# A change to a kernel

A Trainium2 kernel in Tile. Each change is traced through the code before it is run; then its result is given, and at the end why.

## The reference

~~~python
import numpy as np
import jax
import jax.numpy as jnp
def _softmax(x, axis=-1):
    return jax.nn.softmax(x, axis=axis)
def _gelu(x):
    return jax.nn.gelu(x, approximate=True)
def _silu(x):
    return jax.nn.silu(x)
def _sigmoid(x):
    return jax.nn.sigmoid(x)
def _layernorm(x, axis=-1, eps=1e-05):
    m = jnp.mean(x, axis=axis, keepdims=True)
    v = jnp.var(x, axis=axis, keepdims=True)
    return (x - m) / jnp.sqrt(v + eps)
def _scatter_add(tgt, idx, src, axis=0):
    return tgt.at[idx].add(src)
def _segment_sum(src, seg, n):
    return jax.ops.segment_sum(src, seg, n)
kernel_name = 'mk_adaln_ffn_d1_seqx_r2_f89b1b'
def setup_inputs(seed: int=0):
    np.random.seed(seed)
    _w = jnp.asarray
    def _rec_inputs():
        import jax
        import jax.numpy as jnp
        _rk = jax.random.key(seed)
        x = -7.109e-05 + 0.9999 * jax.random.normal(jax.random.fold_in(_rk, 1), (8, 1024, 512), jnp.float32)
        _lenS = 1024 - jax.random.randint(jax.random.fold_in(_rk, 7), (8,), 0, max(1, 1024 // 4) + 1, jnp.int32)
        _lenS2 = 1024 - jax.random.randint(jax.random.fold_in(_rk, 8), (8,), 0, max(1, 1024 // 4) + 1, jnp.int32)
        cond_512 = 0.0061147 + 1.02565 * jax.random.normal(jax.random.fold_in(_rk, 11), (8, 256), jnp.float32)
        return (x, cond_512)
    x, cond_512 = _rec_inputs()
    def _L0_cond_setup():
        import jax, jax.numpy as jnp
        import numpy as np
        W_DIM = 256
        CLAMP = 256.0
        key = jax.random.key(seed)
        ks = jax.random.split(key, 6)
        B, L, C = (8, 4096, 512)
        return {'x': jax.random.normal(ks[0], (B, L, C), dtype=jnp.float32), 'w': jax.random.normal(ks[1], (B, W_DIM), dtype=jnp.float32), 'weight': jax.random.normal(ks[2], (C, C), dtype=jnp.float32), 'bias': jax.random.normal(ks[3], (C,), dtype=jnp.float32), 'affine_w': jax.random.normal(ks[4], (C, W_DIM), dtype=jnp.float32), 'affine_b': jnp.ones((C,), dtype=jnp.float32)}
    _L0_cond_all = _L0_cond_setup()
    _L0_cond_in = {k: v for k, v in _L0_cond_all.items() if k in ('weight', 'bias', 'affine_w', 'affine_b')}
    del _L0_cond_all
    def _L0_ffn_setup():
        import jax, jax.numpy as jnp
        import numpy as np
        B, T, C = (1, 2048, 512)
        E, K = (64, 8)
        G, TG = (8, 4)
        H, HS = (256, 1024)
        STD = 0.02
        def _route(xf, router_w, e_bias):
            S = xf.shape[0]
            scores = jax.nn.sigmoid(xf @ router_w.T)
            sb = scores + e_bias
            epg = E // G
            grp = jax.lax.top_k(sb.reshape(S, G, epg), K // TG)[0].sum(-1)
            gidx = jax.lax.top_k(grp, TG)[1]
            gmask = jnp.zeros((S, G), bool).at[jnp.arange(S)[:, None], gidx].set(True)
            emask = jnp.repeat(gmask, epg, axis=1)
            masked = jnp.where(emask, sb, -jnp.inf)
            topk_idx = jax.lax.top_k(masked, K)[1]
            w = jnp.take_along_axis(scores, topk_idx, axis=1)
            w = w / (w.sum(-1, keepdims=True) + 1e-20)
            return (topk_idx, w)
        key = jax.random.key(seed)
        ks = jax.random.split(key, 9)
        return {'x': jax.random.normal(ks[0], (B, T, C), jnp.float32), 'router_w': jax.random.normal(ks[1], (E, C), jnp.float32) * C ** (-0.5), 'e_bias': jnp.zeros((E,), jnp.float32), 'gate_w': jax.random.normal(ks[2], (E, C, H), jnp.float32) * STD, 'up_w': jax.random.normal(ks[3], (E, C, H), jnp.float32) * STD, 'down_w': jax.random.normal(ks[4], (E, H, C), jnp.float32) * STD, 'sh_gate_w': jax.random.normal(ks[5], (C, HS), jnp.float32) * STD, 'sh_up_w': jax.random.normal(ks[6], (C, HS), jnp.float32) * STD, 'sh_down_w': jax.random.normal(ks[7], (HS, C), jnp.float32) * STD}
    _L0_ffn_all = _L0_ffn_setup()
    _L0_ffn_in = {k: v for k, v in _L0_ffn_all.items() if k in ('router_w', 'e_bias', 'gate_w', 'up_w', 'down_w', 'sh_gate_w', 'sh_up_w', 'sh_down_w')}
    del _L0_ffn_all
    return {'x': x, 'cond_512': cond_512, 'L0_cond_weight': _L0_cond_in['weight'], 'L0_cond_bias': _L0_cond_in['bias'], 'L0_cond_affine_w': _L0_cond_in['affine_w'], 'L0_cond_affine_b': _L0_cond_in['affine_b'], 'L0_ffn_router_w': _L0_ffn_in['router_w'], 'L0_ffn_e_bias': _L0_ffn_in['e_bias'], 'L0_ffn_gate_w': _L0_ffn_in['gate_w'], 'L0_ffn_up_w': _L0_ffn_in['up_w'], 'L0_ffn_down_w': _L0_ffn_in['down_w'], 'L0_ffn_sh_gate_w': _L0_ffn_in['sh_gate_w'], 'L0_ffn_sh_up_w': _L0_ffn_in['sh_up_w'], 'L0_ffn_sh_down_w': _L0_ffn_in['sh_down_w']}
def reference(x, cond_512, L0_cond_weight, L0_cond_bias, L0_cond_affine_w, L0_cond_affine_b, L0_ffn_router_w, L0_ffn_e_bias, L0_ffn_gate_w, L0_ffn_up_w, L0_ffn_down_w, L0_ffn_sh_gate_w, L0_ffn_sh_up_w, L0_ffn_sh_down_w):
    import jax
    import jax.numpy as jnp
    def _L0_cond_ref(x, w, weight, bias, affine_w, affine_b):
        import jax, jax.numpy as jnp
        import numpy as np
        W_DIM = 256
        CLAMP = 256.0
        B, L, C = x.shape
        gain = 1.0 / np.sqrt(W_DIM).astype(np.float32)
        styles = w @ (affine_w * gain).T + affine_b
        ws = weight[None, :, :] * styles[:, None, :]
        dcoefs = jax.lax.rsqrt(jnp.sum(ws * ws, axis=2) + 1e-08)
        xm = x * styles[:, None, :]
        y = jnp.einsum('blc,oc->blo', xm, weight)
        y = y * dcoefs[:, None, :]
        y = jnp.clip(y + bias, -CLAMP, CLAMP)
        return y
    def _L0_ffn_ref(x, router_w, e_bias, gate_w, up_w, down_w, sh_gate_w, sh_up_w, sh_down_w):
        import jax, jax.numpy as jnp
        import numpy as np
        B, T, C = (1, 2048, 512)
        E, K = (64, 8)
        G, TG = (8, 4)
        H, HS = (256, 1024)
        STD = 0.02
        def _route(xf, router_w, e_bias):
            S = xf.shape[0]
            scores = jax.nn.sigmoid(xf @ router_w.T)
            sb = scores + e_bias
            epg = E // G
            grp = jax.lax.top_k(sb.reshape(S, G, epg), K // TG)[0].sum(-1)
            gidx = jax.lax.top_k(grp, TG)[1]
            gmask = jnp.zeros((S, G), bool).at[jnp.arange(S)[:, None], gidx].set(True)
            emask = jnp.repeat(gmask, epg, axis=1)
            masked = jnp.where(emask, sb, -jnp.inf)
            topk_idx = jax.lax.top_k(masked, K)[1]
            w = jnp.take_along_axis(scores, topk_idx, axis=1)
            w = w / (w.sum(-1, keepdims=True) + 1e-20)
            return (topk_idx, w)
        Bq, Tq, Cq = x.shape
        xf = x.reshape(Bq * Tq, Cq)
        shared = jax.nn.silu(xf @ sh_gate_w) * (xf @ sh_up_w) @ sh_down_w
        topk_idx, w = _route(xf, router_w, e_bias)
        fe = topk_idx.reshape(-1)
        order = jnp.argsort(fe, stable=True)
        tok = order // K
        sorted_x = xf[tok]
        group_sizes = jnp.bincount(fe, length=E).astype(jnp.int32)
        g = jax.lax.ragged_dot(sorted_x, gate_w, group_sizes)
        u = jax.lax.ragged_dot(sorted_x, up_w, group_sizes)
        h = jax.nn.silu(g) * u
        o = jax.lax.ragged_dot(h, down_w, group_sizes)
        o = o * w.reshape(-1)[order][:, None]
        routed = jnp.zeros_like(xf).at[tok].add(o)
        return (shared + routed).reshape(Bq, Tq, Cq)
    x = x + _L0_ffn_ref(_L0_cond_ref(x, cond_512, L0_cond_weight, L0_cond_bias, L0_cond_affine_w, L0_cond_affine_b), L0_ffn_router_w, L0_ffn_e_bias, L0_ffn_gate_w, L0_ffn_up_w, L0_ffn_down_w, L0_ffn_sh_gate_w, L0_ffn_sh_up_w, L0_ffn_sh_down_w)
    return x
_drawn_inputs = setup_inputs
def setup_inputs(seed=0):
    import zlib
    import numpy as np
    out = dict(_drawn_inputs(seed))
    spreads = {'L0_cond_affine_b': (1.0, 0.6), 'L0_ffn_e_bias': (0.0, 1.361)}
    factors = {'L0_ffn_router_w': 3.278}
    for name, (base, spread) in spreads.items():
        noise = np.random.default_rng([zlib.crc32(name.encode()), seed]).standard_normal(out[name].shape)
        drawn = base * np.exp(spread * noise) if base else spread * noise
        out[name] = jnp.asarray(drawn.astype(out[name].dtype))
    for name, factor in factors.items():
        out[name] = (out[name] * factor).astype(out[name].dtype)
    return out
~~~

## The kernel

This version passes the check below. Parts that the changes do not touch are left out, as marked.

~~~python
from contextlib import ExitStack
import numpy as np
import concourse.bacc as bacc
import concourse.bass as bass
import concourse.tile as tile
from concourse import mybir
from concourse._compat import with_exitstack
from concourse.bass_utils import run_bass_kernel_spmd
F32 = mybir.dt.float32
F32R = mybir.dt.float32r
I32 = mybir.dt.int32
AF = mybir.ActivationFunctionType
# ... lines 13 to 15 left out
PSUM = bass.MemoryType.PSUM
IOA = bass.IndirectOffsetOnAxis
P = 128
B, L, C = 8, 1024, 512
N = B * L
WD = 256
E, K, H, HS = 64, 8, 256, 1024
G, EPG, TG = 8, 8, 4
TT = 512
NT = N // TT
# ... lines 26 to 51 stand in the diff
    nc = tc.nc
    V, S, PE, GP, SP = nc.vector, nc.scalar, nc.tensor, nc.gpsimd, nc.sync
    def sub(o, a, b):
        V.tensor_tensor(o, a, b, ALU.subtract)
    def split(hi, lo, src):
        S.copy(hi, src)
        sub(lo, src, hi.bitcast(F32))
    y_d = nc.dram_tensor("y_d", [N + NTRASH, C], F32).ap()
    yT_d = nc.dram_tensor("yT_d", [NT, P, KC * TT], F32).ap()
    tab_d = nc.dram_tensor("tab_d", [P * NSB, 2], I32).ap()
    pp = ctx.enter_context(tc.tile_pool(name="pp", bufs=1, reuse_waits="tile"))
    cs = pp.tile([P, C_END], F32, name="cs")
    ident = cs[:, C_ID:C_ID + P]
    ones = cs[:, C_ONE:C_ONE + P]
    idr = pp.tile([P, P], F32R, name="idr")
    tokw = pp.tile([P, NSB, 2], I32, name="tokw")
    iexp = pp.tile([1, NE], I32, name="iexp")
# ... lines 69 to 75 stand in the diff
    hp = dctx.enter_context(tc.tile_pool(name="hp", bufs=2, reuse_waits="tile"))
    psg = dctx.enter_context(tc.tile_pool(name="psg", bufs=3, space=PSUM, reuse_waits="tile"))
    score = rp.tile([P, NB, E], F32, name="score")
    mask = rp.tile([P, E, NB], F32, name="mask")
    ebb = rp.tile([P, E], F32, name="ebb")
# ... lines 81 to 83 left out
    def gate_up(j, c):
        yh, yl = ys[j]
        pr = []
        for q in range(2):
            p_ = psg.tile([P, TT], F32, name="gu")
            n = 0
            for k in range(KC):
                for w_, y_ in ((guh[c], yh), (guh[c], yl), (gul[c], yh)):
                    PE.matmul(p_, lhsT=w_[:, q * KC + k], rhs=y_[k], start=n == 0, stop=n == 3 * KC - 1)
                    n += 1
            pr.append(p_)
        hb[j, c] = pr
    def hidden(j, c):
        pr = hb[j, c]
        h = hp.tile([P, TT], F32, name="h", bufs=1)
        hh = hp.tile([P, TT], F32R, name="hh")
        hl = hp.tile([P, TT], F32R, name="hl")
        S.activation(h, pr[0], AF.Silu)
        V.tensor_tensor(h, h, pr[1], ALU.mult)
# ... lines 103 to 131 left out
        V.tensor_reduce(m1, s4, axis=AX.X, op=ALU.max)
        yield 1.3
        V.tensor_tensor(e4, s4, m1.unsqueeze(2).to_broadcast([P, NG, EPG]), ALU.is_equal)
        V.tensor_reduce(cn, e4, axis=AX.X, op=ALU.add)
        yield 1.3
        V.scalar_tensor_tensor(e4, e4, -BIG, s4, ALU.mult, ALU.add)
        V.tensor_reduce(m2, e4, axis=AX.X, op=ALU.max)
# ... lines 139 to 166 left out
    with ExitStack() as actx:
        wa = actx.enter_context(tc.tile_pool(name="wa", bufs=1, reuse_waits="tile"))
        xa = actx.enter_context(tc.tile_pool(name="xa", bufs=2, reuse_waits="tile"))
        psa = actx.enter_context(tc.tile_pool(name="psa", bufs=1, space=PSUM, reuse_waits="tile"))
# ... lines 171 to 178 left out
        wv = wT.rearrange("(k p) o -> k p o", p=P)
# ... lines 180 to 199 left out
        def styles():
            ps0 = []
            for m in range(KC):
                tag = "py" if m < KC - 1 else "psm"
                ps0.append(psa.tile([P, B], F32, name="ps0", tag=tag, bufs=3 if m < KC - 1 else 1))
# ... lines 205 to 242 left out
            h = xa.tile([P, TT], F32R, name="xh", bufs=6)
            l = xa.tile([P, TT], F32R, name="xl", bufs=6)
# ... lines 245 to 249 left out
        def cond(j, m, each=lambda k: None):
# ... lines 251 to 254 left out
            yh.append(yp.tile([P, TT], F32R, name="yh"))
            yl.append(yp.tile([P, TT], F32R, name="yl"))
            py = psa.tile([P, TT], F32, name="py", bufs=3)
# ... lines 258 to 289 left out
        def rows(j, m):
# ... lines 291 to 310 left out
        with tc.manual_schedule(engines={ET.PE, ET.Activation, ET.DVE}):
            styles()
            for j in range(NT):
# ... lines 314 to 318 left out
                for m in range(KC):
                    if j == 0 and m == 0:
                        cond(0, 0, demod_sum)
                        cond(0, 1)
                        demodulation()
                    elif j or m > 1:
                        cond(j, m)
# ... lines 326 to 334 left out
                if j == 0:
                    V.tensor_copy(idr, ident)
                    split(rhl[:, :, 0], rhl[:, :, 1], rr)
                if j in GUA:
                    load_gu(GUA.index(j))
            cond_lo(NT - 1, KC - 1)
            ys[NT - 1] = st[NT - 1][1:]
            gate_up(NT - 1, 0)
            scores(NT - 2)
# ... lines 344 to 497 stand in the diff
        psb = bctx.enter_context(tc.tile_pool(name="psb", bufs=1, space=PSUM, reuse_waits="tile"))
        sbt = rctx.enter_context(tc.tile_pool(name="sbt", bufs=1, side="right", reuse_waits="tile"))
        psr = rctx.enter_context(tc.tile_pool(name="psr", bufs=1, space=PSUM, side="right", reuse_waits="tile"))
        dnh, dnl = {}, {}
        def fetch_dn(hc):
            gur["d", hc] = xb.tile([P, C], F32, name="dnr", tag="gur")
            SP.dma_start(gur["d", hc], shdn[hc * P:(hc + 1) * P])
        def load_dn(hc):
            raw = gur.pop(("d", hc))
            dnh[hc] = pools["swb"].tile([P, C], F32R, name=f"dnh{hc}")
            dnl[hc] = pools["swb"].tile([P, C], F32R, name=f"dnl{hc}")
            split(dnh[hc], dnl[hc], raw)
        def route_slots():
            for c in range(NB // NBC):
                for cost in route_mask(c):
                    yield cost
            rt = sbt.tile([P, E], F32, name="rt")
            for a in range(0, E, 16):
# ... lines 516 to 595 stand in the diff
            for i, a in enumerate(range(0, E, 8)):
                sc = rp.tile([P, 8, NB], F32, name="sc", tag="sb")
                scf = sc.rearrange("p e b -> p (e b)")
                mk = mask[:, a:a + 8]
                V.tensor_tensor_scan(scf, ones[:, 0:1].to_broadcast([P, 8 * NB]), mk.rearrange("p e b -> p (e b)"), last, ALU.mult, ALU.add)
                V.tensor_copy(car[:, i:i + 1], scf[:, 8 * NB - 1:])
                last = car[:, i:i + 1]
# ... lines 603 to 613 stand in the diff
                bl = slice(c * 8, (c + 1) * 8)
                mv = mask[:, :, bl].rearrange("p e b -> p b e")
                p8 = sbt.tile([P, 8, 8], F32, name="p8")
                for b in range(8):
                    V.max(p8[:, b], mv[:, b])
                yield 1.1
                w8 = sbt.tile([P, 8, 8], F32, name="w8")
                for k in range(K):
                    q = rp.tile([P, 8, E], F32, name="q", tag="e1")
                    V.tensor_tensor(q, mv, p8[:, :, k:k + 1].to_broadcast([P, 8, E]), ALU.is_equal)
                    V.tensor_tensor(q, q, score[:, bl], ALU.mult)
                    V.tensor_reduce(w8[:, :, k:k + 1], q, axis=AX.X, op=ALU.add)
                    yield 1.9
                ws = sbt.tile([P, 8], F32, name="ws")
                V.tensor_reduce(ws, w8, axis=AX.X, op=ALU.add)
                V.tensor_scalar(ws, ws, 1.0e-20, None, ALU.add)
                V.reciprocal(ws, ws)
                tw = twa[:, c]
                V.tensor_tensor(tw[:, :, :, 1].bitcast(F32), w8, ws.unsqueeze(2).to_broadcast([P, 8, 8]), ALU.mult)
                GP.iota(tw[:, :, :, 0], pattern=[[P, 8], [0, 8]], base=c * 8 * P, channel_multiplier=1)
                V.tensor_scalar(p8, p8, -1.0, None, ALU.add)
                si = sbt.tile([P, 8, 8], I32, name="si")
                lo = sbt.tile([P, 8, 8], I32, name="lo")
                yield 1.7
                rr_ = sbt.tile([P, 8, 8], F32, name="rr_")
                r1 = sbt.tile([P, 8, 8], F32, name="r1")
                r2 = sbt.tile([P, 8, 8], F32, name="r2")
# ... lines 641 to 647 stand in the diff
                    V.tensor_scalar(o_, rr_, gp[:, b:b + 1], gs[:, b:b + 1], ALU.is_ge, ALU.mult)
                    if b < TBITS - 1:
                        V.tensor_tensor(r1, r1, r2, ALU.max)
                V.tensor_scalar(si, si, 7, None, ALU.logical_shift_right)
                V.tensor_tensor(si, si, r1, ALU.add)
                V.scalar_tensor_tensor(ad, lo, float(NSB), si, ALU.mult, ALU.add)
                yield 1.8
                for b in range(8):
                    for k in range(K):
                        i_ = GP.indirect_dma_start(tab_d, IOA(ad[:, b, k:k + 1], 0), tw[:, b, k], None)
                        i_ = getattr(i_, "ins", i_)
                        if c or b or k:
                            tc.declare_no_dep(i_, group="slots", reason="each slot is written once")
                        tc.add_to_no_dep_group("slots", i_)
                    yield 0
# ... lines 663 to 669 stand in the diff
        def fetch_y(j, k):
            gur["y", j, k] = xb.tile([P, TT], F32, name="yr", tag="gur")
            SP.dma_start(gur["y", j, k], yT_d[j, :, k * TT:(k + 1) * TT])
        def load_y(j, k):
            yh, yl = ys.setdefault(j, ([], []))
            yh.append(yp.tile([P, TT], F32R, name="yh"))
            yl.append(yp.tile([P, TT], F32R, name="yl"))
            split(yh[k], yl[k], gur.pop(("y", j, k)))
        acc = {}
        def down(j, c):
            hh, hl = hb.pop((j, c))
            if c == 0:
                acc[j] = [psb.tile([P, C], F32, name=f"po{s}") for s in range(4)]
            for s in range(4):
                ts = slice(s * P, (s + 1) * P)
                for n, (h_, w_) in enumerate(((hh, dnh), (hh, dnl), (hl, dnh))):
                    PE.matmul(acc[j][s], lhsT=h_[:, ts], rhs=w_[c], start=c == 0 and n == 0, stop=c == HC - 1 and n == 2)
        xn = {}
        def fetch_res(j):
            for s in range(4):
                r = j * TT + s * P
                xn[s] = xb.tile([P, C], F32, name="xn", bufs=4)
                SP.dma_start(xn[s], x[r:r + P])
        def finish(j):
            for s in range(4):
                r = j * TT + s * P
                V.tensor_tensor(xn[s], xn[s], acc[j][s], ALU.add)
                SP.dma_start(out[r:r + P], xn[s])
            del acc[j]
        with tc.manual_schedule(engines={ET.PE, ET.SP, ET.Activation, ET.DVE}):
            order = [NT - 1] + list(range(NT - 1))
            steps = [(j, c) for j in order for c in range(HC)]
            todo = []
            def fetch(f, g, *a):
                f(*a)
                todo.append((g, a))
            fetch(fetch_dn, load_dn, 0)
            for i, (j, c) in enumerate(steps):
                nxt = steps[i + HC][0] if i + HC < len(steps) else None
                if i:
                    gate_up(j, c)
                now, todo[:] = todo[:], []
                if c == HC - 1:
                    for g, a in now:
# ... lines 714 to 716 left out
                if c < HC - 1:
                    for g, a in now:
                        g(*a)
                if i == len(steps) - 3:
                    assert next(rgen, None) is None
                    rctx.close()
                    c0 = cctx.enter_context(tc.tile_pool(name="c0", bufs=1, side="right", reuse_waits="tile"))
                    psc0 = cctx.enter_context(tc.tile_pool(name="psc0", bufs=1, space=PSUM, side="right", reuse_waits="tile"))
                    allot(c0, kinds, FIRST)
                    allot(psc0, pkinds, dict(pt=1))
# ... lines 727 to 735 stand in the diff
                        finish(steps[i - 1][0])
                if i + 1 < HC:
                    fetch(fetch_dn, load_dn, i + 1)
                if i + len(GUA) < HC:
                    fetch(lambda hc: fetch_gu(hc, xb, 2), load_gu, i + len(GUA))
                if nxt is not None and c >= 4:
                    for k in ((0,), (1,), (2, 3), ())[c - 4]:
                        fetch(fetch_y, load_y, nxt, k)
# ... lines 744 to 752 stand in the diff
    dctx.close()
    with cctx:
        allot(cctx.enter_context(tc.tile_pool(name="cp", bufs=1, reuse_waits="tile")), kinds, None)
        allot(cctx.enter_context(tc.tile_pool(name="psc", bufs=1, space=PSUM, reuse_waits="tile")), pkinds, None)
# ... lines 757 to 772 stand in the diff
)
def _layout(i):
    f = {k: np.asarray(v) for k, v in i.items()}
    a = {}
    x2 = f["x"].reshape(N, C)
# ... lines 778 to 781 left out
    a["vecs"] = np.stack([f["L0_cond_bias"].reshape(KC, P).T, f["L0_cond_affine_b"].reshape(KC, P).T], 1)
# ... lines 783 to 785 left out
    gu_ = lambda w: w.reshape(E, KC, 4, 32, H).transpose(0, 1, 3, 2, 4).reshape(E, P, KC * H)
    dn_ = f["L0_ffn_down_w"].reshape(E, 2, P, C).transpose(0, 2, 1, 3).reshape(E, P, 2 * C)
    a["wexp"] = np.concatenate([gu_(f["L0_ffn_gate_w"]), gu_(f["L0_ffn_up_w"]), dn_], 2)
    gu = np.stack([f["L0_ffn_sh_gate_w"], f["L0_ffn_sh_up_w"]], 0)
# ... lines 790 to 792 left out
    return {k: np.ascontiguousarray(v) for k, v in a.items()}
def kernel(**inputs):
# ... lines 795 to 797 left out
    for name, shape in _SHAPES.items():
        assert arrays[name].shape == shape, (name, arrays[name].shape)
        args.append(nc.dram_tensor(f"in_{name}", shape, F32, kind="ExternalInput").ap())
# ... lines 801 to 805 left out
~~~

## The check

Each version is built for the chip and then run in the instruction-level simulator with its race detector on. The run must end, and the outputs must be finite and agree with the reference within bounds. A version can fail by a data race, a semaphore race, a deadlock, NaN or inf, wrong values, a read of memory that it has not written, or a refusal by the build. The simulator fills memory that was never written with NaN and refuses most reads of bytes that still belong to an earlier tile. Tile gives a tile its slot at its first write; tiles of one tag take their slots in the order in which the code first writes them, while other ready work may be reordered; a deadlock over slots is found when the kernel is built.

## Change 1, to the kernel above

~~~diff
--- before.py
+++ after.py
@@ -26,26 +26,28 @@
 NB = N // P
 KC = C // P
 HC = HS // P
-IT = 256
-NU = N * K // IT
-NX = E // 2
-NSB = (NU + NX) * 2
+QT = 512
+NU = N * K // QT
+NX = E // 4
+NSB = (NU + NX) * 4
 NH = E
-NF = NU - NH // 2
-NE = NH + NF + NX
-NTRASH = 2 * P
-TBITS = 5
+NP = E
+NF = NU - NH // 4 - NP // 2
+NE = NH + NP + NF + NX
+NTRASH = 4 * P
+TBITS = 4
 GROUPS = [(b, 1 << b) for b in range(TBITS - 1, -1, -1)] + [(TBITS, 1)]
 BIG = 1.0e30
 C_ID, C_TRI, C_CUM, C_ONE, C_IOTA = 0, 128, 256, 320, 448
-C_END = C_IOTA + NH + NF + 16
+C_GRP = C_IOTA + NH + NP + NF
+C_END = C_GRP + 8
 def _consts():
     c = np.zeros((P, C_END), np.float32)
     c[:, C_ID:C_ID + P] = np.eye(P)
     c[:, C_TRI:C_TRI + P] = np.triu(np.ones((P, P)), 1)
     c[:E, C_CUM:C_CUM + E] = np.triu(np.ones((E, E)))
     c[:, C_ONE:C_ONE + P] = 1.0
-    c[:, C_IOTA:C_END] = np.concatenate([np.arange(NH), NH + 2 * np.arange(NF), 2 * np.arange(16)])[None, :]
+    c[:, C_IOTA:C_END] = np.concatenate([np.arange(NH), NH + 2 * np.arange(NP), NH + 2 * NP + 4 * np.arange(NF), 4 * np.arange(8)])[None, :]
     return c
 @with_exitstack
 def body(ctx, tc, xT, x, condT, wT, vecs, affT, rwT, ebias, wexp, shgu, shdn, cst, out):
@@ -69,7 +71,7 @@
     tbit = pp.tile([P, 8], I32, name="tbit")
     dctx = ExitStack()
     rctx, cctx = ExitStack(), ExitStack()
-    FIRST = dict(xgm=6, wgm=2, wdm=3, dh=1, dl=1, gh=1, gl=1, xh=1, xl=1)
+    FIRST = dict(xg=2, wg=2, wd=2, gh=1, gl=1, xh=1, xl=1)
     sw = rctx.enter_context(tc.tile_pool(name="sw", bufs=1, side="right", reuse_waits="tile"))
     rp = rctx.enter_context(tc.tile_pool(name="rp", bufs=1, side="right", reuse_waits="tile"))
     yp = dctx.enter_context(tc.tile_pool(name="yp", bufs=6, reuse_waits="tile"))
@@ -344,154 +346,202 @@
             hidden(NT - 1, 0)
             logits(NT - 1)
             scores(NT - 1)
-    wg = {"main": [None] * 2, "tail": [None] * 2}
-    wd = {"main": [None] * 3, "tail": [None] * 3}
-    xg = {"main": [None] * 6, "tail": [None] * 4}
-    gh, gl, xh, xl, dh, dl, hh, hl = ([None] * 3 for _ in range(8))
-    pt, pg, pu, po, hf = ([None] * 2 for _ in range(5))
-    oc = [None] * 4
+    wg, wd, xg, gh, gl, xh, xl, dh, dl, hh, hl, hf, oc, pt, po = ([None] * 2 for _ in range(15))
+    pg = [None] * 4
     kinds = [
-        (wg["main"], [P, 2048], F32, "wgm"), (wd["main"], [P, 1024], F32, "wdm"), (xg["main"], [P, C], F32R, "xgm"),
-        (gh, [P, 2048], F32R, "gh"), (gl, [P, 2048], F32R, "gl"), (xh, [P, KC, IT], F32R, "xh"), (xl, [P, KC, IT], F32R, "xl"),
-        (dh, [P, 1024], F32R, "dh"), (dl, [P, 1024], F32R, "dl"), (hh, [P, 2, IT], F32R, "hh"), (hl, [P, 2, IT], F32R, "hl"),
-        (hf, [P, 2, IT], F32, "hf"), (oc, [P, C], F32, "oc"),
-        (wg["tail"], [P, 2048], F32, "wgt"), (wd["tail"], [P, 1024], F32, "wdt"), (xg["tail"], [P, C], F32R, "xgt"),
+        (wg, [P, 2048], F32, "wg"), (wd, [P, 1024], F32, "wd"), (xg, [P, 4, C], F32R, "xg"),
+        (gh, [P, 2048], F32R, "gh"), (gl, [P, 2048], F32R, "gl"), (xh, [P, KC, QT], F32R, "xh"), (xl, [P, KC, QT], F32R, "xl"),
+        (dh, [P, 1024], F32R, "dh"), (dl, [P, 1024], F32R, "dl"), (hh, [P, 2, QT], F32R, "hh"), (hl, [P, 2, QT], F32R, "hl"),
+        (hf, [P, QT], F32, "hf"), (oc, [P, 4, C], F32, "oc"),
     ]
-    pkinds = [
-        (pt, [P, KC, P], F32R, "pt"), (pg, [P, 2, IT], F32, "pg"), (pu, [P, 2, IT], F32, "pu"), (po, [P, C], F32, "po"),
-    ]
+    pkinds = [(pt, [P, KC, P], F32R, "pt"), (pg, [P, QT], F32, "pg"), (po, [P, C], F32, "po")]
     def allot(pool, kinds, most):
         for lst, shape, dt, name in kinds:
             for q in range(min(len(lst), most.get(name, len(lst)) if most else len(lst))):
                 if lst[q] is None and (not most or name in most):
                     lst[q] = pool.tile(shape, dt, name=f"{name}{q}")
     held = {}
+    bank = [0]
+    turn = {"now": [], "before": []}
+    def behind():
+        turn["before"], turn["now"] = turn["now"] or turn["before"], []
+    def queued(i_):
+        i_ = getattr(i_, "ins", i_)
+        for p in turn["before"]:
+            tc.add_manual_dep(i_, p.name, mybir.DependencyInfo(mybir.DependencyClass.NoSync, mybir.DependencyReason.DATA), reason="the order of GpSimd's transfers")
+        turn["now"].append(i_)
+        return i_
+    def next_pg():
+        bank[0] += 1
+        return pg[bank[0] % 4]
     class Unit:
-        def __init__(self, unit, block, nb, rings, seq, turn, a, b):
-            self.unit, self.block, self.nb, self.t = unit, block, nb, rings
-            self.seq, self.turn, self.a, self.b = seq, turn, a, b
-            self.q = seq % 2
-            self.loaded, self.ready = "", False
-        def x(self, s):
-            r = xg[self.t]
-            return r[(2 * self.turn + s) % len(r)]
-    def load(u, when=None, parts="gdx"):
-        u.loaded += parts
+        def __init__(self, unit, block, nb, q):
+            self.unit, self.block, self.nb, self.q = unit, block, nb, q % 2
+            self.loaded, self.ready = False, False
+    def load(u, when=None):
+        u.loaded = True
         e = SP.value_load(iexp[0:1, u.unit:u.unit + 1], min_val=0, max_val=E - 1)
-        for a, ws in enumerate((wg[u.t], wd[u.t])):
-            if "gd"[a] not in parts:
-                continue
-            q = u.turn % len(ws)
-            src = wexp[bass.ds(e, 1), :, 2048 * a:2048 + 1024 * a].rearrange("a p f -> p (a f)")
-            c, had = when, held.pop((u.t, a, q), None)
-            if when is None:
-                c = None if had is None else e != had
-                held[u.t, a, q] = e
+        had = held.pop(u.q, None)
+        c = when
+        if when is None:
+            c = None if had is None else e != had
+            held[u.q] = e
+        for dst, lo, n in ((wg[u.q], 0, 2048), (wd[u.q], 2048, 1024)):
+            src = wexp[bass.ds(e, 1), :, lo:lo + n].rearrange("a p f -> p (a f)")
             if c is None:
-                SP.dma_start(ws[q], src)
+                SP.dma_start(dst, src)
             else:
-                SP.dma_start(ws[q], src, cond=c)
-        for s in range(u.nb if "x" in parts else 0):
-            GP.indirect_dma_start(u.x(s).bitcast(F32), None, y_d, IOA(tokw[:, u.block + s, 0:1], 0))
-    def prep_x(u, s, p_):
+                SP.dma_start(dst, src, cond=c)
+        behind()
+        for s in range(u.nb):
+            queued(GP.indirect_dma_start(xg[u.q][:, s].bitcast(F32), None, y_d, IOA(tokw[:, u.block + s, 0:1], 0)))
+    def turn_x(u, s):
         for k in range(KC):
-            PE.transpose(p_[:, k], u.x(s)[:, k * P:(k + 1) * P], idr)
+            PE.transpose(pt[s % 2][:, k], xg[u.q][:, s, k * P:(k + 1) * P], idr)
+    def prep_x(u, s):
+        p_ = pt[s % 2]
         sl = slice(s * P, (s + 1) * P)
-        S.copy(xh[u.a][:, :, sl], p_.bitcast(F32))
-        sub(xl[u.a][:, :, sl], p_.bitcast(F32), xh[u.a][:, :, sl].bitcast(F32))
-    def prep_w(u):
-        w_, h_, l_ = wg[u.t][u.turn % 2], gh[u.a], gl[u.a]
-        for c in range(0, 2048, 1024):
-            split(h_[:, c:c + 1024], l_[:, c:c + 1024], w_[:, c:c + 1024])
-    def gate_up_c(u, between):
-        h, g_, u_ = hf[u.q], pg[u.q], pu[u.q]
-        if u.nb == 1:
-            n = 0
-            for k in range(KC):
-                for x_, w_ in ((xh, gh), (xl, gh), (xh, gl)):
-                    wv = w_[u.a].rearrange("p (o k h) -> p k o h", o=2, k=KC)
-                    PE.matmul(g_, lhsT=x_[u.a][:, k, :P], rhs=wv[:, k], start=n == 0, stop=n == 3 * KC - 1)
-                    n += 1
-                if k == 1:
-                    between()
-            split(dh[u.b], dl[u.b], wd[u.t][u.turn % 3])
-            S.activation(h[:, 0], g_[:, 0], AF.Silu)
-            V.tensor_tensor(h[:, 0], h[:, 0], g_[:, 1], ALU.mult)
-            return
-        for o, p_ in ((0, g_), (1024, u_)):
+        S.copy(xh[u.q][:, :, sl], p_.bitcast(F32))
+        sub(xl[u.q][:, :, sl], p_.bitcast(F32), xh[u.q][:, :, sl].bitcast(F32))
+    def prep_w(u, c):
+        sl = slice(c * 1024, (c + 1) * 1024)
+        split(gh[u.q][:, sl], gl[u.q][:, sl], wg[u.q][:, sl])
+    def prep_d(u):
+        split(dh[u.q], dl[u.q], wd[u.q])
+    def part(u, o, m, out):
+        n, w = 0, u.nb * P
+        for k in range(KC):
+            c = 1024 * o + k * H + m * P
+            for w_, x_ in ((gh, xh), (gh, xl), (gl, xh)):
+                PE.matmul(out, lhsT=w_[u.q][:, c:c + P], rhs=x_[u.q][:, k, :w], start=n == 0, stop=n == 3 * KC - 1)
+                n += 1
+    def half(u, i, out):
+        n = 0
+        for k in (0, 1) if i == 0 else (2, 3):
+            for x_, w_ in ((xh, gh), (xl, gh), (xh, gl)):
+                wv = w_[u.q].rearrange("p (o k h) -> p k o h", o=2, k=KC)
+                PE.matmul(out.rearrange("p (o h) -> p o h", o=2), lhsT=x_[u.q][:, k, :P], rhs=wv[:, k], start=n == 0 and i == 0, stop=n == 5 and i == 1)
+                n += 1
+    def gate_up_c(u):
+        if u.nb == 4:
             for m in range(2):
-                n = 0
-                for k in range(KC):
-                    c = o + k * H + m * P
-                    for w_, x_ in ((gh, xh), (gh, xl), (gl, xh)):
-                        PE.matmul(p_[:, m], lhsT=w_[u.a][:, c:c + P], rhs=x_[u.a][:, k], start=n == 0, stop=n == 3 * KC - 1)
-                        n += 1
-            if o == 0:
-                between()
-        split(dh[u.b], dl[u.b], wd[u.t][u.turn % 3])
-        S.activation(h, g_, AF.Silu)
-        V.tensor_tensor(h, h, u_, ALU.mult)
-        split(hh[u.b], hl[u.b], h)
+                g_, u_ = next_pg(), next_pg()
+                h = hf[m]
+                part(u, 0, m, g_)
+                yield None
+                part(u, 1, m, u_)
+                def first(g_=g_, u_=u_, h=h):
+                    S.activation(h, g_, AF.Silu)
+                    V.tensor_tensor(h, h, u_, ALU.mult)
+                def second(h=h, m=m):
+                    split(hh[u.q][:, m], hl[u.q][:, m], h)
+                yield first, second
+        elif u.nb == 2:
+            g_, u_ = next_pg(), next_pg()
+            h = hf[u.q]
+            for o, p_ in ((0, g_), (1, u_)):
+                for m in range(2):
+                    part(u, o, m, p_[:, m * 256:(m + 1) * 256])
+                    if o == 0 and m == 1:
+                        yield lambda: S.activation(h, g_, AF.Silu), lambda: None
+                    elif m == 0:
+                        yield None
+            def second():
+                o_ = [a[u.q][:, :, :256] for a in (hh, hl)]
+                split(*o_, h.rearrange("p (m s) -> p m s", m=2))
+            yield lambda: V.tensor_tensor(h, h, u_, ALU.mult), second
+        else:
+            p_ = next_pg()
+            h = hf[u.q]
+            half(u, 0, p_)
+            yield None
+            half(u, 1, p_)
+            def first():
+                S.activation(h[:, :256], p_[:, :256], AF.Silu)
+                V.tensor_tensor(h[:, :256], h[:, :256], p_[:, 256:], ALU.mult)
+            yield first, lambda: None
     def turn_h(u):
-        h, p_ = hf[u.q], pu[u.q]
+        p_ = next_pg()
         for m in range(2):
-            PE.transpose(p_[:, m, :P], h[:, 0, m * P:(m + 1) * P], ident)
-        split(hh[u.b][:, :, :P], hl[u.b][:, :, :P], p_[:, :, :P])
+            PE.transpose(p_[:, m * P:(m + 1) * P], hf[u.q][:, m * P:(m + 1) * P], ident)
+        split(hh[u.q][:, :, :P], hl[u.q][:, :, :P], p_[:, :2 * P].rearrange("p (m s) -> p m s", m=2))
     def down_c(u):
-        prev = None
+        prev = []
+        behind()
         for s in range(u.nb):
-            p_ = po[(u.seq + s) % 2]
+            p_ = po[s % 2]
             n = 0
             for k in range(2):
                 for h_, w_ in ((hh, dh), (hh, dl), (hl, dh)):
-                    PE.matmul(p_, lhsT=h_[u.b][:, k, s * P:(s + 1) * P], rhs=w_[u.b][:, k * C:(k + 1) * C], start=n == 0, stop=n == 5)
+                    PE.matmul(p_, lhsT=h_[u.q][:, k, s * P:(s + 1) * P], rhs=w_[u.q][:, k * C:(k + 1) * C], start=n == 0, stop=n == 5)
                     n += 1
-            ob = oc[(2 * u.seq + s) % 4]
-            wgt = tokw[:, u.block + s, 1:2].bitcast(F32)
-            S.mul(ob, p_, wgt)
-            i_ = GP.indirect_dma_start(out, IOA(tokw[:, u.block + s, 0:1], 0), ob, None, compute_op=ALU.add)
-            i_ = getattr(i_, "ins", i_)
-            if s:
-                tc.declare_no_dep(i_, prev, reason="an item's rows differ")
-            prev = i_
+            S.mul(oc[u.q][:, s], p_, tokw[:, u.block + s, 1:2].bitcast(F32))
+            i_ = queued(GP.indirect_dma_start(out, IOA(tokw[:, u.block + s, 0:1], 0), oc[u.q][:, s], None, compute_op=ALU.add))
+            for p in prev:
+                tc.declare_no_dep(i_, p, reason="a unit's rows differ")
+            prev.append(i_)
     def step(j, units):
         last = units[j - 1] if j >= 1 else None
-        def between():
-            if last is not None and last.nb == 1:
+        cur = units[j] if 0 <= j < len(units) else None
+        nxt = units[j + 1] if 0 <= j + 1 < len(units) else None
+        for u in units[max(j + 1, 0):j + 3]:
+            if not u.loaded:
+                load(u)
+        todo = []
+        if nxt is not None and not nxt.ready:
+            todo = list(range(nxt.nb))
+        turned = last is None or last.nb > 1
+        turns, w = len(todo), 0
+        def turn_more(n):
+            got = [todo.pop(0) for _ in range(min(n, len(todo)))]
+            for s in got:
+                turn_x(nxt, s)
+            return got
+        ask = 1 if cur is None or cur.nb > 1 else 2
+        for i, after in enumerate(gate_up_c(cur) if cur is not None else ()):
+            got = turn_more(ask)
+            if not turned:
                 turn_h(last)
-        for u in units[max(j + 1, 0):j + 3]:
-            rest = "".join(q for q in "gdx" if q not in u.loaded)
-            if rest:
-                load(u, None, rest)
-        if 0 <= j + 1 < len(units) and not units[j + 1].ready:
-            for s in range(units[j + 1].nb):
-                prep_x(units[j + 1], s, pt[(units[j + 1].seq + s) % 2])
-            prep_w(units[j + 1])
-        if 0 <= j < len(units):
-            gate_up_c(units[j], between)
-        else:
-            between()
+                turned = True
+            if after is None:
+                for s in got:
+                    prep_x(nxt, s)
+                if i == 2:
+                    prep_d(cur)
+                continue
+            after[0]()
+            for s in got:
+                prep_x(nxt, s)
+            after[1]()
+            if cur.nb == 1:
+                prep_d(cur)
+            if nxt is not None and not nxt.ready:
+                for c in range(w, w + 1 if cur.nb > 1 else 2):
+                    prep_w(nxt, c)
+                w += 1
+        while todo:
+            for s in turn_more(2):
+                prep_x(nxt, s)
+        if cur is None and nxt is not None and not nxt.ready:
+            for c in range(2):
+                prep_w(nxt, c)
+        if not turned:
+            turn_h(last)
         if last is not None:
             down_c(last)
-    units, nh, nf = [], 0, 0
-    for i in range(NH + NF):
-        if i % 9 in (6, 8):
-            units.append(Unit(nh, nh, 1, "tail", i, nh, i % 3, i % 3))
-            nh += 1
-        else:
-            units.append(Unit(NH + nf, NH + 2 * nf, 2, "main", i, nf, i % 3, i % 3))
-            nf += 1
-    groups, r, turn = {}, 0, 0
-    for n, (b, size) in enumerate(GROUPS):
-        j = 9 * (9 + 4 * n) + 2
-        fa = [q for q in range(3) if q != (j + 1) % 3]
-        fb = [q for q in range(3) if q != j % 3]
-        groups[j] = (b, [
-            Unit(NH + NF + r + q, 2 * (NU + r + q), 2, "tail", j + 1 + q, turn + q, fa[q % 2], fb[q % 2])
-            for q in range(size)
-        ])
+    units, count = [], [0, 0, 0]
+    for i in range(NH + NP + NF):
+        kind = (0, 2, 1, 2, 0, 2, 1, 2, 0, 1, 2, 0, 1)[i % 13]
+        n = count[kind]
+        count[kind] += 1
+        units.append((
+            lambda: Unit(n, n, 1, i), lambda: Unit(NH + n, NH + 2 * n, 2, i), lambda: Unit(NH + NP + n, NH + 2 * NP + 4 * n, 4, i),
+        )[kind]())
+    assert count == [NH, NP, NF]
+    groups, r = [], 0
+    for b, size in GROUPS:
+        groups.append((b, [Unit(NH + NP + NF + r + q, 4 * (NU + r + q), 4, q) for q in range(size)]))
         r += size
-        turn += size
     with ExitStack() as bctx:
         pools["swb"] = bctx.enter_context(tc.tile_pool(name="swb", bufs=1, reuse_waits="tile"))
         xb = bctx.enter_context(tc.tile_pool(name="xb", bufs=2, reuse_waits="tile"))
@@ -516,80 +566,92 @@
                 V.tensor_reduce(rt[:, a:a + 16], mask[:, a:a + 16], axis=AX.X, op=ALU.add)
                 yield 1.1
             ps = psr.tile([P, 512], F32, name="ps")
-            ecnt = sbt.tile([E, 8], F32, name="ecnt")
+            ecnt = sbt.tile([E, 12], F32, name="ecnt")
             eci = sbt.tile([E, 4], I32, name="eci")
             PE.matmul(ps[:E, 0:1], lhsT=rt, rhs=ones[:, 0:1], start=True, stop=True)
             V.tensor_scalar(ecnt[:, 0:1], ps[:E, 0:1], float(P - 1), None, ALU.add)
             V.tensor_copy(eci[:, 0:1], ecnt[:, 0:1])
             V.tensor_scalar(eci[:, 0:1], eci[:, 0:1], 7, None, ALU.logical_shift_right)
-            V.tensor_scalar(eci[:, 1:2], eci[:, 0:1], 1, None, ALU.logical_shift_right)
-            V.tensor_scalar(eci[:, 2:3], eci[:, 0:1], 1, None, ALU.bitwise_and)
-            V.tensor_copy(ecnt[:, 1:3], eci[:, 1:3])
-            yield 1.5
-            PE.matmul(ps[:E, 1:3], lhsT=cs[:E, C_CUM:C_CUM + E], rhs=ecnt[:, 1:3], start=True, stop=True)
-            PE.matmul(ps[:, 3:5], lhsT=ones[:E], rhs=ecnt[:, 1:3], start=True, stop=True)
-            V.tensor_copy(ecnt[:, 3:5], ps[:E, 1:3])
-            ti = sbt.tile([P, 4], I32, name="ti")
+            V.tensor_scalar(eci[:, 1:2], eci[:, 0:1], 2, None, ALU.logical_shift_right)
+            V.tensor_scalar(eci[:, 2:3], eci[:, 0:1], 1, 1, ALU.logical_shift_right, ALU.bitwise_and)
+            V.tensor_scalar(eci[:, 3:4], eci[:, 0:1], 1, None, ALU.bitwise_and)
+            V.tensor_copy(ecnt[:, 1:4], eci[:, 1:4])
+            yield 1.7
+            PE.matmul(ps[:E, 1:4], lhsT=cs[:E, C_CUM:C_CUM + E], rhs=ecnt[:, 1:4], start=True, stop=True)
+            PE.matmul(ps[:, 4:7], lhsT=ones[:E], rhs=ecnt[:, 1:4], start=True, stop=True)
+            ti = sbt.tile([P, 8], I32, name="ti")
             tf = sbt.tile([P, 4], F32, name="tf")
             tb = sbt.tile([P, 2, 8], I32, name="tb")
             gp = sbt.tile([P, 8], F32, name="gp")
             gs = sbt.tile([P, 8], F32, name="gs")
-            V.tensor_scalar(ti[:, 0:1], ps[:, 4:5], 1.0, None, ALU.add)
+            V.tensor_scalar(ti[:, 0:1], ps[:, 6:7], 1.0, None, ALU.add)
             V.tensor_scalar(ti[:, 1:2], ti[:, 0:1], 1, None, ALU.logical_shift_right)
             V.tensor_copy(tf[:, 0:1], ti[:, 1:2])
-            V.tensor_scalar(ti[:, 2:3], ps[:, 3:4], tf[:, 0:1], float(-NU), ALU.add, ALU.add)
-            V.tensor_scalar(tbit[:, TBITS:TBITS + 1], ti[:, 2:3], TBITS, None, ALU.logical_shift_right)
-            V.tensor_tensor(ti[:, 3:4], ti[:, 2:3], tbit[:, TBITS:TBITS + 1], ALU.subtract)
-            yield 1.2
+            V.tensor_scalar(ti[:, 2:3], ps[:, 5:6], tf[:, 0:1], 1.0, ALU.add, ALU.add)
+            V.tensor_scalar(ti[:, 3:4], ti[:, 2:3], 1, None, ALU.logical_shift_right)
+            V.tensor_copy(tf[:, 1:2], ti[:, 3:4])
+            V.tensor_scalar(ti[:, 4:5], ps[:, 4:5], tf[:, 1:2], float(-NU), ALU.add, ALU.add)
+            V.tensor_scalar(tbit[:, TBITS:TBITS + 1], ti[:, 4:5], TBITS, None, ALU.logical_shift_right)
+            V.tensor_tensor(ti[:, 5:6], ti[:, 4:5], tbit[:, TBITS:TBITS + 1], ALU.subtract)
+            yield 1.8
             off = 0
             for b in range(TBITS - 1, -1, -1):
-                V.tensor_scalar(tbit[:, b:b + 1], ti[:, 3:4], b, 1, ALU.logical_shift_right, ALU.bitwise_and)
-                V.tensor_scalar(tb[:, 0, b:b + 1], ti[:, 3:4], b + 1, b + 1, ALU.logical_shift_right, ALU.logical_shift_left)
-                V.tensor_scalar(tb[:, 1, b:b + 1], tb[:, 0, b:b + 1], -2.0, 2.0 * off, ALU.mult, ALU.add)
+                V.tensor_scalar(tbit[:, b:b + 1], ti[:, 5:6], b, 1, ALU.logical_shift_right, ALU.bitwise_and)
+                V.tensor_scalar(tb[:, 0, b:b + 1], ti[:, 5:6], b + 1, b + 1, ALU.logical_shift_right, ALU.logical_shift_left)
+                V.tensor_scalar(tb[:, 1, b:b + 1], tb[:, 0, b:b + 1], -4.0, 4.0 * off, ALU.mult, ALU.add)
                 off += 1 << b
             yield 1.5
             V.tensor_copy(gp[:, :TBITS], tb[:, 0, :TBITS])
             V.memset(gp[:, TBITS:TBITS + 1], float(off))
             V.tensor_tensor(gs[:, :TBITS], tb[:, 1, :TBITS], tbit[:, :TBITS], ALU.mult)
-            V.tensor_scalar(ecnt[:, 5:6], ecnt[:, 3:4], tf[:E, 0:1], 2.0, ALU.add, ALU.mult)
+            V.tensor_scalar(ecnt[:, 4:5], ps[:E, 1:2], tf[:E, 1:2], 4.0, ALU.add, ALU.mult)
+            V.tensor_scalar(ecnt[:, 5:6], ps[:E, 2:3], tf[:E, 0:1], 2.0, ALU.add, ALU.mult)
+            V.tensor_copy(ecnt[:, 6:7], ps[:E, 3:4])
             g2 = sbt.tile([E, 8], F32, name="g2")
             ex = sbt.tile([E, NX], F32, name="ex")
-            V.tensor_scalar(g2[:, :TBITS + 1], gp[:E, :TBITS + 1], 2.0, 2.0 * NU, ALU.mult, ALU.add)
+            V.tensor_scalar(g2[:, :TBITS + 1], gp[:E, :TBITS + 1], 4.0, 4.0 * NU, ALU.mult, ALU.add)
             off = 0
             for b, n in GROUPS:
-                V.tensor_scalar(ex[:, off:off + n], cs[:E, C_END - 16:C_END - 16 + n], g2[:, b:b + 1], None, ALU.add)
+                V.tensor_scalar(ex[:, off:off + n], cs[:E, C_GRP:C_GRP + n], g2[:, b:b + 1], None, ALU.add)
                 off += n
-            yield 1.5
+            yield 1.8
             ic = sbt.tile([E, NE], F32, name="ic")
-            for o, blk in ((0, cs[:E, C_IOTA:C_END - 16]), (NH + NF, ex)):
+            for o, blk in ((0, cs[:E, C_IOTA:C_GRP]), (NE - NX, ex)):
                 q = ic[:, o:o + blk.shape[-1]]
                 V.tensor_scalar(q, blk, ecnt[:, 4:5], None, ALU.is_ge)
                 V.scalar_tensor_tensor(q, blk, ecnt[:, 5:6], q, ALU.is_ge, ALU.add)
+                V.scalar_tensor_tensor(q, blk, ecnt[:, 6:7], q, ALU.is_ge, ALU.add)
             PE.matmul(ps[:1, 192:192 + NE], lhsT=ones[:E, 0:1], rhs=ic, start=True, stop=True)
-            dg = sbt.tile([E, 3, E], F32, name="dg")
-            e6 = sbt.tile([E, 4], F32, name="e6")
-            V.tensor_scalar(e6[:, 1:2], ecnt[:, 5:6], float(P), None, ALU.mult)
-            V.scalar_tensor_tensor(e6[:, 0:1], ecnt[:, 1:2], -float(IT), e6[:, 1:2], ALU.mult, ALU.add)
-            V.tensor_tensor(e6[:, 2:3], ecnt[:, 4:5], ecnt[:, 2:3], ALU.subtract)
+            dg = sbt.tile([E, 5, E], F32, name="dg")
+            e6 = sbt.tile([E, 8], F32, name="e6")
+            V.tensor_scalar(e6[:, 1:2], ecnt[:, 4:5], float(P), None, ALU.mult)
+            V.scalar_tensor_tensor(e6[:, 0:1], ecnt[:, 1:2], -float(QT), e6[:, 1:2], ALU.mult, ALU.add)
+            V.scalar_tensor_tensor(e6[:, 2:3], ecnt[:, 2:3], -2.0, ecnt[:, 5:6], ALU.mult, ALU.add)
             V.scalar_tensor_tensor(e6[:, 2:3], e6[:, 2:3], float(P), e6[:, 1:2], ALU.mult, ALU.subtract)
-            yield 1.8
-            for q in range(3):
+            V.scalar_tensor_tensor(e6[:, 3:4], ecnt[:, 2:3], 2.0 * P, e6[:, 1:2], ALU.mult, ALU.add)
+            V.tensor_tensor(e6[:, 4:5], ecnt[:, 6:7], ecnt[:, 3:4], ALU.subtract)
+            V.tensor_tensor(e6[:, 4:5], e6[:, 4:5], ecnt[:, 5:6], ALU.subtract)
+            V.tensor_scalar(e6[:, 4:5], e6[:, 4:5], float(P), None, ALU.mult)
+            yield 2.0
+            for q in range(5):
                 V.tensor_scalar(dg[:, q], ident[:E, :E], e6[:, q:q + 1], None, ALU.mult)
             ie = sbt.tile([1, 2, NE], F32, name="ie")
             V.tensor_scalar(ie[:, 0], ps[:1, 192:192 + NE], E - 0.5, -float(E), ALU.is_gt, ALU.mult)
             V.tensor_tensor(ie[:, 1], ie[:, 0], ps[:1, 192:192 + NE], ALU.add)
+            V.tensor_scalar(ie[:, 0], ie[:, 1], E - 0.5, -float(E), ALU.is_gt, ALU.mult)
+            V.tensor_tensor(ie[:, 1], ie[:, 0], ie[:, 1], ALU.add)
             V.tensor_scalar(iexp, ie[:, 1], float(E - 1), None, ALU.min)
             PE.matmul(ps[:, 64:128], lhsT=cs[:, C_TRI:C_TRI + P], rhs=rt, start=True, stop=True)
-            PE.matmul(ps[:, 192:192 + 3 * E], lhsT=ones[:E], rhs=dg.rearrange("p a e -> p (a e)"), start=True, stop=True)
-            yield 2.0
+            PE.matmul(ps[:, 192:192 + 5 * E], lhsT=ones[:E], rhs=dg.rearrange("p a e -> p (a e)"), start=True, stop=True)
+            yield 2.5
             bs = sbt.tile([P, E], F32, name="bs")
             ec = sbt.tile([P, E], F32, name="ec")
-            odd = sbt.tile([P, 2, E], F32, name="odd")
+            odd = sbt.tile([P, 4, E], F32, name="odd")
             V.tensor_tensor_scan(ec, ones[:, 0:1].to_broadcast([P, E]), rt, 0.0, ALU.mult, ALU.add)
             V.tensor_tensor(bs, rt, ec, ALU.subtract)
             V.tensor_tensor(bs, bs, ps[:, 64:128], ALU.add)
             V.tensor_tensor(bs, bs, ps[:, 192:192 + E], ALU.add)
-            V.tensor_copy(odd, ps[:, 192 + E:192 + 3 * E].rearrange("p (a e) -> p a e", e=E))
+            V.tensor_copy(odd, ps[:, 192 + E:192 + 5 * E].rearrange("p (a e) -> p a e", e=E))
             yield 1.3
             last = 0.0
             car = sbt.tile([P, 8], F32, name="car")
@@ -603,11 +665,15 @@
                 V.tensor_tensor(sc, sc, bs[:, a:a + 8].unsqueeze(2).to_broadcast([P, 8, NB]), ALU.add)
                 yield 1.9
                 dd = rp.tile([P, 8, NB], F32, name="dd", tag="e1")
-                V.tensor_tensor(dd, sc, odd[:, 0, a:a + 8].unsqueeze(2).to_broadcast([P, 8, NB]), ALU.is_gt)
-                V.tensor_tensor(dd, dd, odd[:, 1, a:a + 8].unsqueeze(2).to_broadcast([P, 8, NB]), ALU.mult)
+                d2 = rp.tile([P, 8, NB], F32, name="d2")
+                for d_, o_ in ((dd, 0), (d2, 2)):
+                    V.tensor_tensor(d_, sc, odd[:, o_, a:a + 8].unsqueeze(2).to_broadcast([P, 8, NB]), ALU.is_gt)
+                    V.tensor_tensor(d_, d_, odd[:, o_ + 1, a:a + 8].unsqueeze(2).to_broadcast([P, 8, NB]), ALU.mult)
+                    yield 1.4
+                V.tensor_tensor(dd, dd, d2, ALU.add)
                 V.tensor_tensor(sc, sc, dd, ALU.add)
                 V.tensor_tensor(mk, mk, sc, ALU.mult)
-                yield 1.9
+                yield 2.1
             twa = tokw[:, :N * K // P].rearrange("p (c b k) w -> p c b k w", b=8, k=K)
             ada = sbt.tile([P, NB // 8, 8, K], I32, name="ada")
             for c in range(NB // 8):
@@ -641,7 +707,7 @@
                 ad = ada[:, c]
                 V.tensor_copy(si, p8)
                 V.tensor_scalar(lo, si, P - 1, None, ALU.bitwise_and)
-                V.tensor_scalar(ad, si, 8, None, ALU.logical_shift_right)
+                V.tensor_scalar(ad, si, 9, None, ALU.logical_shift_right)
                 V.tensor_scalar(rr_, ad, float(-NU), None, ALU.add)
                 for b in range(TBITS - 1, -1, -1):
                     o_ = r1 if b == TBITS - 1 else r2
@@ -663,7 +729,7 @@
             GP.dma_start(tokw, tab_d.rearrange("(p s) w -> p s w", p=P))
             yield 0
         tini = tokw
-        GP.iota(tini[:, :, 0].rearrange("p (s two) -> p s two", two=2), pattern=[[0, NSB // 2], [P, 2]], base=N, channel_multiplier=1)
+        GP.iota(tini[:, :, 0].rearrange("p (s four) -> p s four", four=4), pattern=[[0, NSB // 4], [P, 4]], base=N, channel_multiplier=1)
         GP.memset(tini[:, :, 1], 0)
         SP.dma_start(tab_d.rearrange("(p s) w -> p s w", p=P), tini)
         rgen = route_slots()
@@ -727,9 +793,11 @@
                     load(units[0])
                     load(units[1])
                 if i == len(steps) - 2:
-                    prep_w(units[0])
+                    prep_w(units[0], 0)
+                    prep_w(units[0], 1)
                 if i == len(steps) - 1:
-                    prep_x(units[0], 0, pt[0])
+                    turn_x(units[0], 0)
+                    prep_x(units[0], 0)
                 if i:
                     down(*steps[i - 1])
                     if c == 0:
@@ -744,9 +812,8 @@
                 if c == HC - 1:
                     fetch_res(j)
                 spent = 0.0
-                while i and spent < 2.0:
+                while i and spent < 3.6:
                     spent += next(rgen, 9.0)
-            prep_x(units[0], 1, pt[0])
             units[0].ready = True
             down(*steps[-1])
             finish(NT - 2)
@@ -757,16 +824,15 @@
         with tc.manual_schedule(engines={ET.PE, ET.SP, ET.Activation, ET.DVE}):
             bits = [nc.values_load(tbit[0:1, b:b + 1], min_val=0, max_val=1) for b in range(TBITS + 1)]
             for j in range(-1, len(units) + 1):
-                for b, tail in [groups[j + 2]] if j + 2 in groups else []:
-                    for it in tail[:2]:
-                        load(it, bits[b] > 0)
                 step(j, units)
-                for b, tail in [groups[j]] if j in groups else []:
-                    with tc.If(bits[b] > 0):
-                        for q in range(-1, len(tail) + 1):
-                            step(q, tail)
-                    for q in [q for q in held if q[0] == "tail"]:
-                        del held[q]
+            for b, tail in groups:
+                held.clear()
+                load(tail[0], bits[b] > 0)
+                turn["now"], turn["before"] = [], []
+                with tc.If(bits[b] > 0):
+                    for q in range(-1, len(tail) + 1):
+                        step(q, tail)
+                turn["now"], turn["before"] = [], []
 _SHAPES = dict(
     xT=(NT, P, KC * TT), x=(N, C), condT=(WD, B), wT=(C, C), vecs=(P, 2, KC), affT=(WD, C), rwT=(C, E),
     ebias=(1, E), wexp=(E, P, 3072), shgu=(HC, P, 2 * KC * P), shdn=(HS, C), cst=(P, C_END),
~~~

### Trace

1. The hunks, in order.
 - Constants: `IT=256` becomes `QT=512`, `NP` is added, `NX`, `NSB`, `NF`, `NTRASH`, `TBITS` and the `cst` columns change.
 - `FIRST`: new early tiles of `c0`.
 - The expert section: all rings become 2 long (`pg` 4), `wd` goes from 3 to 2, `xg` holds four blocks. `load`, `prep_*`, `gate_up_c`, `down_c`, `step` and the unit order are rewritten.
 - `route_slots`: three classes (quads, pairs, singles) instead of two. `ecnt`, `ti`, `dg`, `e6`, `odd` widen and tile `d2` is new.
 - The slot address shifts by 9. The iota of `tini` has period 4.
 - The call sites: `prep_w` in two parts, `turn_x` added, the routing budget 3.6, the groups run after the main loop.

2. Counts. `NU = 65536/512 = 128`, `NX = 16`, `NSB = 144*4 = 576`, `NF = 128-16-32 = 80`, `NE = 64+64+80+16 = 224`. `GROUPS` sizes are 8+4+2+1+1 = 16 = `NX`. The kind cycle of 13 holds four 0s, four 1s and five 2s; 208/13 = 16 cycles give 64, 64 and 80, so the assert holds. `C_GRP = 656`, `C_END = 664`, and the concatenation is 64+64+80+8 = 216 = 664-448. Consistent.

3. Blocks. Singles use 0..63, pairs 64..191, quads 192..511, extras 512..575: exactly `NSB`. The filler rows are `N + 128*(block%4) + p`, so four blocks of one unit name different trash rows, and `NTRASH = 512` covers them. Who fills the trash rows of `y_d` is in left-out lines and is not guessed at.

4. PSUM. In `ps`, `192:192+5*E` ends at column 512, one bank exactly. Columns 1:7 are now read later, but later matmuls write 192.. and 64:128, so the data stays; a start clears bits, not data, as the Trainium skill's PSUM page states. After the shared phase pt 2 + pg 4 + po 2 = 8 banks. Fits.

5. Does SBUF still fit? `FIRST` was 12+16+12+4+4+8+8+4+4 = 72 KiB. Now it is xg 16 + wg 16 + wd 8 + gh 8 + gl 8 + xh 8 + xl 8 = 72 KiB, unchanged. Later, the remaining tiles are gh/gl 16, xh/xl 16, dh/dl 16, hh/hl 16, hf 4, oc 16 = 84 KiB, so 156 KiB plus roughly 9 KiB of `pp`: under 208. The routing tiles grow about 3 KiB, partly repaid by `cs`, `iexp`, `ic`, `ie`; no total can be formed there.

6. Is the routing arithmetic right? Quads start at `4*tf1`, with `tf1 = ceil((pairs+tf0)/2)`. `e6` 1 is the quad end, `e6` 2 pair start minus quad end, `e6` 3 the quad end plus 256 per pair, `e6` 4 single start minus pair end. A rank past both thresholds lands at single start plus remainder. The two subtractions of `E` bring the count 128+n to n. The excess `ti4` is at least 0, because the blocks number at least 512. This closes.

7. Can the routing generator miss its assert at `len(steps) - 3`? The budget rises by 1.6 over about 124 steps, while the printed costs rise by a few tens in all. It ends earlier than before.

8. The rings of length 2. In `step(j)` the first lines are `for u in units[max(j + 1, 0):j + 3]: if not u.loaded: load(u)`, so unit j+2 is loaded at the start of step j. It has the same `q` as unit j. What of unit j in the ring is still needed then?
 - `xg[q]`: unit j was transposed in step j-1 by `turn_x(nxt, s)`. Already consumed.
 - `wg[q]`: unit j was split in step j-1 by `prep_w(nxt, c)`. Already consumed.
 - `wd[q]`: the reader is `prep_d`, `split(dh[u.q], dl[u.q], wd[u.q])`. It is called only as `prep_d(cur)`, in step j itself: at `i == 2` for pairs and quads, after `after[1]()` for singles.

9. So is `wd[q]` overwritten before its read? By hand:
 - Before the loop: `load(units[0])` fills `wd[0]`, `load(units[1])` fills `wd[1]`. No `prep_d` runs.
 - j = -1: units 0 and 1 are already loaded; nothing is split into `dh`.
 - j = 0: `units[1:3]` loads unit 2 (first pair, q = 0), writing `wd[0]`. Then unit 0 (first single) runs its gate/up and `prep_d(units[0])` reads `wd[0]`, now holding unit 2's expert. `down_c(units[0])` in step 1 multiplies unit 0's hidden values by that.
 - j = 1: unit 3 is loaded into `wd[1]`, then `prep_d(units[1])` reads it.
 - j = 100: unit 102 goes to `wd[0]`, then unit 100 is split from it.
 - j = 206 and 207: no unit j+2 exists, so these two read their own weights.
 The old code had `wd` of 3 and read `wd[u.t][u.turn % 3]`, which kept unit j's slot free of unit j+2.

10. Could a line hide this? The condition `e != had` skips the transfer only when unit j+2 has unit j's expert. That happens for some quads of one expert, but the unit order mixes singles, pairs and quads, whose experts advance separately. Most units therefore get another expert's down weights. Tile orders the read after the write that precedes it in the code, so this is neither a race nor a deadlock: the values are finite, fully written and wrong. Groups with more than two units repeat it.

11. Remaining places. The four `pg` banks: in a quad step `turn_h` takes a third bank after the first gate matmuls, and the bank reused next has been read by `first`. `half` keeps one start and one stop in its bank. `queued` adds edges to earlier transfers only, so the printed order gives no cycle. The scatter-adds within a unit name different rows.

12. Size of the error: the routed term is small beside x (about 0.01 against 1), so a loose bound might hide it. The high/low F32R splitting throughout suggests a tight bound. The wrong down weights occur on every schedule. The forecast is finite but wrong values; a refusal by the builder or an ordering fault is only possible.

Verdict before the run: it gives wrong values (chance of passing: 6 in 100).

### Result

The version gave wrong values.

~~~text
output 0 (8, 1024, 512): relative error 3.381e-02 (under 2e-2 is asked for); farthest at (4, 328, 74): -0.0010918338084593415 for 0.2782979905605316
~~~

## Trying a fix

Steps 8 and 9 found it: `load` of unit j+2 rewrites `wd[q]` before `prep_d(cur)` of unit j reads it. The message's 3.381e-02 against 2e-2, farthest at (4, 328, 74), is that finite error; `prep_d` must come before the loads, which needs no third `wd` tile.

~~~diff
--- before.py
+++ after.py
@@ -485,4 +485,6 @@
         cur = units[j] if 0 <= j < len(units) else None
         nxt = units[j + 1] if 0 <= j + 1 < len(units) else None
+        if cur is not None:
+            prep_d(cur)
         for u in units[max(j + 1, 0):j + 3]:
             if not u.loaded:
@@ -507,6 +509,4 @@
                 for s in got:
                     prep_x(nxt, s)
-                if i == 2:
-                    prep_d(cur)
                 continue
             after[0]()
@@ -514,6 +514,4 @@
                 prep_x(nxt, s)
             after[1]()
-            if cur.nb == 1:
-                prep_d(cur)
             if nxt is not None and not nxt.ready:
                 for c in range(w, w + 1 if cur.nb > 1 else 2):
~~~

Unit j's split now precedes the load of unit j+2 in the code, so the load waits for it, in the main loop and in the groups. `dh[q]` and `dl[q]` were last read by `down_c` of unit j-2, at the end of step j-1, so they are free. No tile is added, and the `e != had` skip stays right. The remaining risk is a second fault in the slot arithmetic or the `hf` and `pg` rings that the wrong values hid; the recount finds none. Chance of passing: 88 in 100.

The patched version passed the check.

The run confirms that no other fault fails this check; it was not run on a chip. The patch cures the fault: `prep_d(cur)` reads `wd[q]` before `load` refills it, in the main loop and the groups, and `wd` stays two long. It gives up the split's place inside the loop over `gate_up_c(cur)`: the split now heads the step, and the refill waits for it. No other printed place needs mending.

## Why change 1 failed

The deciding rule, read from the code, is program order over a ring: Tile makes a read see the last write before it in the code. A load two units ahead into a ring of two is right only if the current unit's last read comes first.

`wg` and `xg` met this because `prep_w(nxt, c)` and `turn_x(nxt, s)` consume them one step earlier. `wd` was protected before the change by its three slots, `wd[u.t][u.turn % 3]`. A chip would be harmed too, since the program itself names the wrong weights; not run there.

The trace in hindsight. Steps 8 and 9 decided it, with the right cause. Recounted, steps 2 to 5 hold: 64, 64 and 80 units, 576 blocks, 72 KiB early and 84 KiB later, 8 banks.

Step 12 is likely too low in "about 0.01 against 1": the error is 3.381e-02, and two independent terms of equal size differ by about 1.41 times either, so the routed term is likely near 0.024. Its "suggests a tight bound" was a guess; the bound is 2e-2. Step 3 left the trash rows of `y_d` open because those lines are left out. The patched version keeps the routing arithmetic of step 6 and the banks of step 11, which settles those doubts for the simulator only.

To carry over. When a change shortens a buffer ring or moves a buffer's reader to a later step, compare the prefetch distance with the step of the last read, ring by ring: a load two units ahead, issued before the current unit's read, needs three slots; with two, the read must come first.
